# A change to a kernel

A Trainium2 kernel in raw Bass for eight cores. Each change is traced through the code before it is run; then its result is given, and at the end why.

## The inputs

From the reference program:

~~~python
kernel_name = 'mk_xattn_seq_d2_seqx_r8_94ce6d'
~~~

The reference program's inputs, by name, type and shape, before any split over the cores:

~~~text
x: float32 [4, 256, 256]
ctx_2048: float32 [4, 256, 256]
mask_BxS2_bf1: bool [4, 256]
L0_xattn_Wq: float32 [256, 256]
L0_xattn_Wk: float32 [256, 256]
L0_xattn_Wv: float32 [256, 256]
L0_xattn_Wo: float32 [256, 256]
L0_xattn_ln_gamma: float32 [256]
L0_xattn_ln_beta: float32 [256]
L0_xattn_gate: float32 [1]
L1_xattn_ln1_scale: float32 [256]
L1_xattn_ln1_offset: float32 [256]
L1_xattn_wq1: float32 [256, 2048]
L1_xattn_bq1: float32 [2048]
L1_xattn_wk1: float32 [256, 2048]
L1_xattn_bk1: float32 [2048]
L1_xattn_wv1: float32 [256, 2048]
L1_xattn_bv1: float32 [2048]
L1_xattn_wo1: float32 [2048, 256]
L1_xattn_bo1: float32 [256]
L1_xattn_bias_k1: float32 [1, 1, 16, 128]
L1_xattn_bias_v1: float32 [1, 1, 16, 128]
L1_xattn_ln2_scale: float32 [256]
L1_xattn_ln2_offset: float32 [256]
L1_xattn_wq2: float32 [256, 2048]
L1_xattn_bq2: float32 [2048]
L1_xattn_wk2: float32 [256, 2048]
L1_xattn_bk2: float32 [2048]
L1_xattn_wv2: float32 [256, 2048]
L1_xattn_bv2: float32 [2048]
L1_xattn_wo2: float32 [2048, 256]
L1_xattn_bo2: float32 [256]
L1_xattn_bias_k2: float32 [1, 1, 16, 128]
L1_xattn_bias_v2: float32 [1, 1, 16, 128]
L1_xattn_ln_mlp_scale: float32 [256]
L1_xattn_ln_mlp_offset: float32 [256]
L1_xattn_w_fc1: float32 [256, 1024]
L1_xattn_b_fc1: float32 [1024]
L1_xattn_w_fc2: float32 [1024, 256]
L1_xattn_b_fc2: float32 [256]
~~~

## The kernel

This version passes the check below. Parts that the changes do not touch are left out, as marked.

~~~python
from contextlib import ExitStack
import numpy as np
import concourse.bass as bass
from concourse import mybir
from concourse.alu_op_type import AluOpType as ALU
ACT = mybir.ActivationFunctionType
F32 = mybir.dt.float32
F32R = mybir.dt.float32r
U8 = mybir.dt.uint8
AX_X = mybir.AxisListType.X
P = 128
CORES = 8
BATCH, SEQ, HID = 4, 256, 256
QH = BATCH * SEQ // CORES // P
assert QH == 1
KT = HID // P
TT = SEQ // P
HEADS = 16
EPS = 1e-5
HD0 = HID // HEADS
SLOT0 = 32
HT0 = P // HD0
# ... lines 23 to 26 left out
LAYERS = 2
HD = 128
SCALE = float(HD) ** -0.5
QUAD = 4
QW = QUAD * HD
QUADS = LAYERS * HEADS // QUAD
LQ = HEADS // QUAD
PAIRS = LAYERS * HEADS // 2
LP = HEADS // 2
TOK = SEQ + 1
KW = SEQ + 2
FF = 1024
FT = FF // P
WARM_UP = 10
VSLOTS = 4
PT_SLOTS = 4
WSLOTS = 2
W2_AT, W2_PARTS = 10, 4
C_LN = 0
NORMS = 4
C_GATE = C_LN + NORMS * 2 * KT
C_B1 = C_GATE + 1
C_OWN = C_B1 + FT
C_BQ = C_OWN + G0_PAIR
C_BK = C_BQ + LAYERS * HEADS
C_BIASK = C_BK + LAYERS * HEADS
C_BIASV = C_BIASK + LAYERS * HEADS
C_END = C_BIASV + LAYERS * HEADS
G0 = HEADS // 2
V, K, Q, A = "V", "K", "Q", "A"
GATED_FILL = {1: [(V, 0, 0)], 2: [(V, 0, 1)], 3: [(K, 0)], 4: [(K, 1)], 5: [(V, 1, 0)], 6: [(V, 1, 1)], 7: [(K, 2)],
              8: [(K, 3)], 9: [(V, 2, 0)]}
END_FILL = [
# ... lines 60 to 63 left out
STEP_FILL = {
# ... lines 65 to 67 left out
BETA_AT = {2: -8, 3: -5, 4: 0, 5: 1, 6: 7, 7: 9}
GATED_AT = -(G0 + 3)
ACT_HI = {-12: [(V, 0, 0), (V, 0, 1)], -11: [(K, 0, 0)], -10: [(K, 0, 1)], -9: [(V, 1, 0)], -8: [(V, 1, 1)],
# ... lines 71 to 75 left out
POOL_LO = {-12: [(V, 0, 1)], -11: [(K, 0, 0)], -10: [(K, 0, 1)], -9: [(V, 1, 0)],
# ... lines 77 to 95 left out
RING = projection_order()
RING_AT = {item: i for i, item in enumerate(RING)}
RING_BANKS = 3
def build_program(nc, x_rows, x_t, ctx_rows, ctx_t, mask_rows, cols, ident_in, w0q, w0k, w0v, w0o,
                  wv, wk, wq, wo, bv_rows, out_rows, w1, w2, out):
    with ExitStack() as ctx:
        def sb(name, shape, dt=F32, on=ctx):
            return on.enter_context(nc.sbuf_tensor(name, shape, dt))
        def sem(name):
            return ctx.enter_context(nc.semaphore(name))
        sc = ctx.enter_context(nc.psum_tensor("sc", [P, 2, 512], F32))
        pt_ps = ctx.enter_context(nc.psum_tensor("pt_ps", [P, 512], F32))
        a_ps = ctx.enter_context(nc.psum_tensor("a_ps", [P, 512], F32))
        o_ps = ctx.enter_context(nc.psum_tensor("o_ps", [P, 512], F32))
        ring = [ctx.enter_context(nc.psum_tensor(f"ring{i}", [P, 512], F32)) for i in range(RING_BANKS)]
        def ring_bank(item):
            return ring[RING_AT[item] % RING_BANKS]
        prm = sb("prm", [P, C_END])
        ident = sb("ident", [P, P])
        x = sb("x", [P, HID])
        xb = sb("xb", [P, HID])
        xn = sb("xn", [P, HID])
        zero, eps = sb("zero", [P, P]), sb("eps", [P, 1])
        hT = sb("hT", [P, KT, P])
        rows_b = sb("rows_b", [P, LAYERS + 1, HID])
        ln_st, ln_mv = sb("ln_st", [P, TT, 6]), sb("ln_mv", [P, TT, 2])
        ln_sd, ln_rstd = sb("ln_sd", [P, TT]), sb("ln_rstd", [P, TT])
        ct_raw = sb("ct_raw", [P, KT, SEQ])
        ctxH, ctxL = sb("ctxH", [P, KT, SEQ], F32R), sb("ctxL", [P, KT, SEQ], F32R)
        unread = sb("unread", [P, 2 * NORMS])
        told = sb("told", [P, 2])
        nb, sm, rs = sb("nb", [P, 2, 2]), sb("sm", [P, 2, 2]), sb("rs", [P, 2, 2])
        pr = sb("pr", [P, 2, 2, KW])
        pt = sb("pt", [P, PT_SLOTS, 512])
        wv_raw, wk_raw, wq_raw = [sb(n, [P, 2, KT * QW]) for n in ("wv_raw", "wk_raw", "wq_raw")]
        wo_raw = sb("wo_raw", [P, QUAD * HID])
        wvH, wvL = sb("wvH", [P, WSLOTS, KT, QW], F32R), sb("wvL", [P, WSLOTS, KT, QW], F32R)
        wkH, wkL = sb("wkH", [P, WSLOTS, KT, QW], F32R), sb("wkL", [P, WSLOTS, KT, QW], F32R)
        woH, woL = sb("woH", [P, 2, QUAD, HID], F32R), sb("woL", [P, 2, QUAD, HID], F32R)
        bv_s, beta_s = sb("bv_s", [QUADS, 2, QW]), sb("beta_s", [QUADS, QW])
        beta = sb("beta", [P, 2, QW])
        beta_rows = nc.dram_tensor("beta_rows", (QUADS, QW), F32).ap()
        kb_d = sb("kb_d", [P, LAYERS * HEADS])
        kb_s = sb("kb_s", [P, LAYERS * HEADS])
        kbH, kbL = sb("kbH", [P, LAYERS * HEADS], F32R), sb("kbL", [P, LAYERS * HEADS], F32R)
        qH, qL = sb("qH", [P, 2, 2, P], F32R), sb("qL", [P, 2, 2, P], F32R)
        kH, kL = sb("kH", [P, VSLOTS, QUAD, KW], F32R), sb("kL", [P, VSLOTS, QUAD, KW], F32R)
        v = sb("v", [P, VSLOTS, TT, QW])
        a_last = sb("a_last", [P, 2, P])
# ... lines 145 to 160 left out
        w1_s = sb("w1_s", [P, KT, FF])
        w2_s, w2H, w2L = sb("w2_s", [P, FT, HID]), sb("w2H", [P, FT, HID], F32R), sb("w2L", [P, FT, HID], F32R)
        gel = wq_raw[:, 0].rearrange("p (f q) -> p f q", q=P)
        gelH, gelL = [t[:, 0].rearrange("p k (f q) -> p (k f) q", q=P) for t in (wvH, wvL)]
        res = sb("res", [P, HID])
        d_crows = [sem(f"d_crows{t}") for t in range(TT)]
        d_xt, d_w0q, d_prm, d_ident, d_w0k, d_w0v, d_w0o = [
            sem("d_" + n) for n in ("xt", "w0q", "prm", "ident", "w0k", "w0v", "w0o")]
        d_ct, d_mask, d_x, d_rows, d_w1, d_w2, d_out = [
            sem("d_" + n) for n in ("ct", "mask", "x", "rows", "w1", "w2", "out")]
        d_wv, d_wk, d_wq, d_beta = [[sem(f"d_{n}{i}") for i in range(2)] for n in ("wv", "wk", "wq", "beta")]
        d_bv, d_rows_out = sem("d_bv"), sem("d_rows_out")
        d_wo = [sem(f"d_wo{h}") for h in range(2)]
        c_hi, c_lo = sem("c_hi"), sem("c_lo")
        wv_hi, wv_lo, wk_hi, wk_lo = [
            [sem(f"{n}{i}") for i in range(WSLOTS)] for n in ("wv_hi", "wv_lo", "wk_hi", "wk_lo")]
        wo_hi, wo_lo = sem("wo_hi"), sem("wo_lo")
        beta_done, kb_diff, kb_scaled, kb_hi, kb_lo, kb_in = [
            sem(n) for n in ("beta_done", "kb_diff", "kb_scaled", "kb_hi", "kb_lo", "kb_in")]
        ln_stat, ln_agg, ln_dev, ln_rs, ln_xn, ln_tr, ln_aff = [
            sem(n) for n in ("ln_stat", "ln_agg", "ln_dev", "ln_rs", "ln_xn", "ln_tr", "ln_aff")]
        consts = sem("consts")
        q0_mm, q0m_hi, q0m_lo, k0_mm, k0_hi, k0_lo, v0_mm, v0_zero, v0_cp = [
            sem(n) for n in ("q0_mm", "q0m_hi", "q0m_lo", "k0_mm", "k0_hi", "k0_lo",
                             "v0_mm", "v0_zero", "v0_cp")]
        mask_s, mask_ready, gate_t, a0_cp, o0_mm = [
            sem(n) for n in ("mask_s", "mask_ready", "gate_t", "a0_cp", "o0_mm")]
        s_mm, s_max, s_exp, s_rs, s_norm, t_mm, pt_cp, pv_mm = [
            sem(n) for n in ("s_mm", "s_max", "s_exp", "s_rs", "s_norm", "t_mm", "pt_cp", "pv_mm")]
        a_hi, a_lo, o_mm, x_add, xb_add = [sem(n) for n in ("a_hi", "a_lo", "o_mm", "x_add", "xb_add")]
        q_mm, q_hi, q_lo, k_mm, k_hi, k_lo, v_mm, v_add = [
            sem(n) for n in ("q_mm", "q_hi", "q_lo", "k_mm", "k_hi", "k_lo", "v_mm", "v_add")]
        f1_mm, f1_gelu, w2_hi, w2_lo, gel_hi, gel_lo, f2_mm, f2_add = [
            sem(n) for n in ("f1_mm", "f1_gelu", "w2_hi", "w2_lo", "gel_hi", "gel_lo", "f2_mm", "f2_add")]
        as_f32 = lambda ap: ap.bitcast(F32)
        def w2_part(tile, i):
            f = FT // W2_PARTS
            return tile[:, i * f:(i + 1) * f, :]
        def context_bank(kt):
            return (ring_bank("LN0"), pt_ps)[kt]
        def gated_head(k, h):
            return k // 2 * HG0 + k % 2 + 2 * h
        def three_passes(pe, dst, lhs, rhs, first, last):
            pe.matmul(dst, lhs[0], rhs[0], start=first, stop=False)
            pe.matmul(dst, lhs[0], rhs[1], start=False, stop=False)
            return pe.matmul(dst, lhs[1], rhs[0], start=False, stop=last)
# ... lines 207 to 220 left out
        def split_count(n, halves):
            return n // WSLOTS * 2 + halves
        def heads_bank(p, h):
            hh = h if p == PAIRS - 1 else p % 2 * 2 + h
            return (ring_bank((A, p)) if p == PAIRS - 1 else a_ps)[:, hh * P:(hh + 1) * P]
        def half(ap, h):
            return ap[:, h * 512:(h + 1) * 512]
        def flat(ap):
            return ap.rearrange("p a b -> p (a b)")
        block = ctx.enter_context(nc.Block())
        @block.sync
        def _(sp):
            def load_wv(n):
                if n >= 2:
                    sp.wait_ge(wv_hi[(n - 2) % WSLOTS], split_count(n - 2, 2))
                    sp.wait_ge(wv_lo[(n - 2) % WSLOTS], split_count(n - 2, 2))
                sp.dma_start(wv_raw[:, n % 2, :], wv[n]).then_inc(d_wv[n % 2], 16)
            def load_wk(n):
                if n >= 2:
                    sp.wait_ge(wk_hi[(n - 2) % WSLOTS], split_count(n - 2, 2))
                    sp.wait_ge(wk_lo[(n - 2) % WSLOTS], split_count(n - 2, 2))
                sp.dma_start(wk_raw[:, n % 2, :], wk[n]).then_inc(d_wk[n % 2], 16)
            def load_beta(n):
                if n >= 2:
                    sp.wait_ge(v_add, TT * (n - 2) + TT)
                if n == 0:
                    sp.wait_ge(d_rows_out, 16)
                src = beta_rows[n]
                sp.dma_start(beta[:, n % 2, :], bass.AP(tensor=src.tensor, offset=src.offset,
                                                        ap=[[0, P], [1, QW]])).then_inc(d_beta[n % 2], 16)
            def load_wq(n):
                if n >= 2:
                    sp.wait_ge(q_mm, 2 * (n - 2) + 2)
                sp.dma_start(wq_raw[:, n % 2, :], wq[n]).then_inc(d_wq[n % 2], 16)
            def load_wo(n, h):
                if n >= 1:
                    sp.wait_ge(wo_hi, 2 * n + h - 1)
                    sp.wait_ge(wo_lo, 2 * n + h - 1)
                sp.dma_start(half(wo_raw, h), half(wo[n], h)).then_inc(d_wo[h], 16)
            def load_w1():
                sp.wait_ge(x_add, 1)
                sp.dma_start(flat(w1_s[:, :, :]), w1).then_inc(d_w1, 16)
            def load_w2():
                sp.wait_ge(x_add, 1)
                sp.dma_start(flat(w2_s[:, :, :]), w2).then_inc(d_w2, 16)
            for t in range(TT):
                sp.dma_start(c_rows[:, t, :], ctx_rows[:, t * HID:(t + 1) * HID]).then_inc(d_crows[t], 16)
            sp.dma_start(ident[:, :], ident_in).then_inc(d_ident, 16)
            sp.dma_start(flat(bv_s[:, :, :]), bv_rows).then_inc(d_bv, 16)
            sp.dma_start(prm[:, :], cols).then_inc(d_prm, 16)
            sp.dma_start(flat(xt_raw[:, :, :]), x_t).then_inc(d_xt, 16)
            sp.dma_start(flat(w0q_s[:, :, :]), w0q).then_inc(d_w0q, 16)
            sp.dma_start(flat(w0k_s[:, :, :]), w0k).then_inc(d_w0k, 16)
            sp.dma_start(mask8[:, :], mask_rows).then_inc(d_mask, 16)
            sp.dma_start(flat(w0v_s[:, :, :]), w0v).then_inc(d_w0v, 16)
            sp.dma_start(flat(ct_raw[:, :, :]), ctx_t).then_inc(d_ct, 16)
            sp.wait_ge(beta_done, 1)
            sp.dma_start(beta_rows, beta_s[:, :]).then_inc(d_rows_out, 16)
            load_wv(0)
            load_wk(0)
            load_wv(1)
            load_beta(0)
            load_wk(1)
            load_beta(1)
            sp.dma_start(flat(w0o_s[:, :, :]), w0o).then_inc(d_w0o, 16)
            sp.dma_start(x[:, :], x_rows).then_inc(d_x, 16)
            sp.dma_start(flat(rows_b[:, :, :]), bass.AP(tensor=out_rows.tensor, offset=out_rows.offset,
                                                        ap=[[0, P], [1, (LAYERS + 1) * HID]])).then_inc(d_rows, 16)
            done_at = {item[:2]: step for step in sorted(POOL_LO) for item in POOL_LO[step]}
            later = [(2 * (n - 1) + h, load_wo, n, h) for n in range(1, QUADS) for h in range(2)]
            for n in range(2, QUADS):
                later += [(done_at[V, n - 2], load_wv, n), (BETA_AT[n], load_beta, n),
                          (done_at[K, n - 2], load_wk, n), (2 * (n - 2) - 1, load_wq, n)]
            later += [(-8, load_wq, 0), (-6, load_wq, 1), (-5, load_wo, 0, 0), (-5, load_wo, 0, 1)]
            later += [(5, load_w2), (7, load_w1)]
            for step, load, *quad in sorted(later, key=lambda entry: entry[0]):
                load(*quad)
            sp.wait_ge(f2_add, 1)
            sp.dma_start(out, res[:, :]).then_inc(d_out, 16)
            sp.wait_ge(d_out, 16)
        @block.tensor
        def _(pe):
            def take_bank(item):
                i = RING_AT[item]
                if i >= RING_BANKS:
                    pe.wait_ge(*released(RING[i - RING_BANKS]))
                return ring_bank(item)
            def norm_transposes(i):
                pe.wait_ge(ln_xn, TT + i)
                for kt in range(KT):
                    mm = pe.transpose(pt_ps[:, kt * P:(kt + 1) * P], xn[:, kt * P:(kt + 1) * P], ident[:, :])
                mm.then_inc(ln_tr, 1)
            def project_v(n, tt):
                dst = take_bank((V, n, tt))
                pe.wait_ge(wv_lo[n % WSLOTS], split_count(n, 2))
                for kt in range(KT):
                    t = slice(tt * P, (tt + 1) * P)
                    w = n % WSLOTS
                    mm = three_passes(pe, dst[:, :], (ctxH[:, kt, t], ctxL[:, kt, t]),
                                      (wvH[:, w, kt, :], wvL[:, w, kt, :]), kt == 0, kt == KT - 1)
                mm.then_inc(v_mm, 1)
            def project_k(p):
                dst = take_bank((K, p))
                n = p // 2
                pe.wait_ge(wk_lo[n % WSLOTS], split_count(n, 2))
                for h in range(2):
                    for kt in range(KT):
                        c = (p % 2 * 2 + h) * HD
                        mm = three_passes(pe, dst[:, h * SEQ:(h + 1) * SEQ],
                                          (wkH[:, n % WSLOTS, kt, c:c + HD], wkL[:, n % WSLOTS, kt, c:c + HD]),
                                          (ctxH[:, kt, :], ctxL[:, kt, :]), kt == 0, kt == KT - 1)
                mm.then_inc(k_mm, 1)
            def project_q(p):
                dst = take_bank((Q, p))
                n = p // 2
                pe.wait_ge(d_wq[n % 2], 16 * (n // 2 + 1))
                pe.wait_ge(ln_aff, KT * (p // LP + 2))
                for h in range(2):
                    for kt in range(KT):
                        c = kt * QW + (p % 2 * 2 + h) * HD
                        mm = pe.matmul(dst[:, h * P:(h + 1) * P], wq_raw[:, n % 2, c:c + HD], hT[:, kt, :],
                                       start=kt == 0, stop=kt == KT - 1)
                mm.then_inc(q_mm, 1)
            def fill(items):
                for item in items:
                    if item[0] == V:
                        project_v(*item[1:])
                    else:
                        project_k(*item[1:])
            def keep_warm(products):
                for _ in range(products):
                    pe.matmul(sc[:, 0, 0:P], zero[:, :], zero[:, :], start=True, stop=True)
            pe.wait_ge(consts, 1)
            keep_warm(WARM_UP)
            pe.wait_ge(d_ident, 16)
            for tt in range(TT):
                pe.wait_ge(ln_xn, tt + 1)
                for kt in range(KT):
                    mm = pe.transpose(context_bank(kt)[:, tt * P:(tt + 1) * P], c_n[:, tt, kt * P:(kt + 1) * P],
                                      ident[:, :])
            mm.then_inc(ln_tr, 1)
            pe.wait_ge(d_xt, 16)
            pe.wait_ge(d_w0q, 16)
# ... lines 364 to 368 left out
            def gated_keys(t):
                if t == 0:
                    pe.wait_ge(d_w0k, 16)
                    pe.wait_ge(ln_aff, KT)
                else:
                    pe.wait_ge(k0_lo, t)
                for kt in range(KT):
                    mm = pe.matmul(ring_bank("K0")[:, t * SEQ:(t + 1) * SEQ], w0k_s[:, kt, t * P:(t + 1) * P],
                                   anT[:, kt, :], start=kt == 0, stop=kt == KT - 1)
                mm.then_inc(k0_mm, 1)
            def gated_rows():
                dst = a_ps
                pe.wait_ge(d_w0v, 16)
                for tt in range(TT):
                    for kt in range(KT):
                        mm = pe.matmul(dst[:, tt * HID:(tt + 1) * HID], anT[:, kt, tt * P:(tt + 1) * P],
                                       w0v_s[:, kt, :], start=kt == 0, stop=kt == KT - 1)
                mm.then_inc(v0_mm, 1)
            def transposes(s):
                pe.wait_ge(s_norm, s + 1)
                if s >= 1:
                    pe.wait_ge(pt_cp, s)
                for h in range(2):
                    for tt in range(TT):
                        c = (h * TT + tt) * P
                        mm = pe.transpose(pt_ps[:, c:c + P], pr[:, s % 2, h, tt * P:(tt + 1) * P], ident[:, :])
                mm.then_inc(t_mm, 1)
# ... lines 396 to 423 left out
            def gated_output(g):
                if g == 0:
                    pe.wait_ge(d_w0o, 16)
                pe.wait_ge(a0_cp, g + 1)
                mm = pe.matmul(o_ps[:, 0:HID], a0[:, g, :], w0o_s[:, g, :], start=g == 0, stop=g == NG0 - 1)
                if g == NG0 - 1:
                    mm.then_inc(o0_mm, 1)
# ... lines 431 to 462 left out
            def values(p):
                n = p // 2
                pe.wait_ge(pt_cp, G0 + p + 1)
                pe.wait_ge(v_add, TT * n + TT)
                if p == 0:
                    pe.wait_ge(a0_cp, NG0)
# ... lines 469 to 472 left out
                for h in range(2):
                    hh = p % 2 * 2 + h
                    for tt in range(TT):
                        mm = pe.matmul(heads_bank(p, h), v[:, n % VSLOTS, tt, hh * HD:(hh + 1) * HD],
                                       pt[:, (G0 + p) % PT_SLOTS, (h * TT + tt) * P:(h * TT + tt + 1) * P],
                                       start=tt == 0, stop=tt == TT - 1)
                mm.then_inc(pv_mm, 1)
            def output(p):
                n = p // 2
                if p == PAIRS - 1:
                    pe.wait_ge(a_hi, 2 * PAIRS)
                    pe.wait_ge(d_wo[1], 16 * QUADS)
                    for h in range(2):
                        mm = pe.matmul(o_ps[:, 0:HID], a_last[:, h, :], wo_raw[:, (2 + h) * HID:(3 + h) * HID],
                                       start=False, stop=h == 1)
                    mm.then_inc(o_mm, 1)
                    return
                pe.wait_ge(a_lo, 2 * p + 2)
                pe.wait_ge(wo_lo, 2 * n + 1 + p % 2)
                if p % LP == 0:
                    pe.wait_ge(x_add, p // LP + 1)
                for h in range(2):
                    hh = p % 2 * 2 + h
                    mm = three_passes(pe, o_ps[:, 0:HID], (aH[:, p % 2, h, :], aL[:, p % 2, h, :]),
                                      (woH[:, n % 2, hh, :], woL[:, n % 2, hh, :]),
                                      p % LP == 0 and h == 0, p % LP == LP - 1 and h == 1)
                mm.then_inc(o_mm, 1)
# ... lines 500 to 532 left out
            output(p - 3)
            pe.wait_ge(xb_add, LAYERS)
            pe.matmul(o_ps[:, 0:HID], ident[:, :], xb[:, :], start=False, stop=False)
            transposes(G0 + p)
            values(p - 1)
            output(p - 2)
            values(p)
            output(p - 1)
            output(p)
            keep_warm(9)
            norm_transposes(NORMS - 1)
            keep_warm(4)
            pe.wait_ge(d_w1, 16)
            for i in range(FT // 2):
                dst = take_bank(("F", i))
                for j in range(2):
                    f = 2 * i + j
                    for kt in range(KT):
                        if f == 0:
                            pe.wait_ge(ln_aff, KT * (NORMS - 1) + kt + 1)
                        mm = pe.matmul(dst[:, j * P:(j + 1) * P], w1_s[:, kt, f * P:(f + 1) * P], hT[:, kt, :],
                                       start=kt == 0, stop=kt == KT - 1)
                mm.then_inc(f1_mm, 1)
            pe.wait_ge(w2_lo, W2_PARTS)
            pe.wait_ge(xb_add, LAYERS + 1)
            for f in range(FT):
                pe.wait_ge(gel_lo, f // 2 + 1)
                mm = three_passes(pe, o_ps[:, 0:HID], (gelH[:, f, :], gelL[:, f, :]), (w2H[:, f, :], w2L[:, f, :]),
                                  f == 0, f == FT - 1)
            mm.then_inc(f2_mm, 1)
        @block.scalar
        def _(act):
            def norm_affine(i, kt, dst, src):
                act.wait_ge(ln_tr, i + 1)
                c = C_LN + i * 2 * KT + kt
                act.activation(dst, src, ACT.Identity, bias=prm[:, c + KT:c + KT + 1],
                               scale=prm[:, c:c + 1]).then_inc(ln_aff, 1)
            def gated_keys_hi(t):
                act.wait_ge(k0_mm, t + 1)
                act.activation(k0H[:, t, :], ring_bank("K0")[:, t * SEQ:(t + 1) * SEQ], ACT.Copy).then_inc(k0_hi, 1)
            def load_table(func, i):
                act.activation(unread[:, i:i + 1], eps[:, :], func)
            def norm_deviation(i):
                tiles = TT if i == 0 else 1
                act.wait_ge(ln_agg, TT + i)
                act.activation(ln_sd[:, 0:tiles], ln_mv[:, 0:tiles, 1], ACT.Sqrt,
                               bias=eps[:, :]).then_inc(ln_dev, 1)
            def splits_hi(step):
                for kind, n, h in ACT_HI.get(step, []):
                    raw, hi, loaded, done, used = {
                        V: (wv_raw, wvH, d_wv, wv_hi, v_mm), K: (wk_raw, wkH, d_wk, wk_hi, k_mm)}[kind]
                    act.wait_ge(loaded[n % 2], 16 * (n // 2 + 1))
                    if n >= WSLOTS:
                        act.wait_ge(used, 2 * (n - WSLOTS) + 2)
                    act.activation(half(flat(hi[:, n % WSLOTS]), h), half(raw[:, n % 2, :], h),
                                   ACT.Copy).then_inc(done[n % WSLOTS], 1)
            def exponentials(s, src, scale, width):
                act.wait_ge(s_max, s + 1)
                if s >= 2:
                    act.wait_ge(t_mm, s - 1)
                    act.wait_ge(s_rs, s - 1)
                for h in range(2):
                    e = act.activation(pr[:, s % 2, h, 0:width], src[:, h, 0:width], ACT.Exp,
                                       bias=nb[:, s % 2, h:h + 1], scale=scale, accum_out=sm[:, s % 2, h:h + 1])
                e.then_inc(s_exp, 1)
            def copy_transposed(s):
                act.wait_ge(t_mm, s + 1)
                if s >= PT_SLOTS:
                    act.wait_ge(pv_mm, s - PT_SLOTS + 1)
                act.activation(pt[:, s % PT_SLOTS, :], pt_ps[:, :], ACT.Copy).then_inc(pt_cp, 1)
            def key_hi(p):
                act.wait_ge(k_mm, p + 1)
                n = p // 2
                if n >= VSLOTS:
                    act.wait_ge(s_mm, G0 + 2 * (n - VSLOTS) + 2)
                act.activation(kH[:, n % VSLOTS, p % 2 * 2:p % 2 * 2 + 2, 0:SEQ],
                               ring_bank((K, p))[:, :].rearrange("p (h t) -> p h t", h=2),
                               ACT.Copy, scale=SCALE).then_inc(k_hi, 1)
            def query_hi(p):
                act.wait_ge(q_mm, p + 1)
                if p >= 2:
                    act.wait_ge(s_mm, G0 + p - 1)
                for h in range(2):
                    c = C_BQ + 2 * p + h
                    act.activation(qH[:, p % 2, h, :], ring_bank((Q, p))[:, h * P:(h + 1) * P], ACT.Identity,
                                   bias=prm[:, c:c + 1]).then_inc(q_hi, 1)
            def values_hi(p):
                act.wait_ge(pv_mm, G0 + p + 1)
                if p >= 2:
                    act.wait_ge(o_mm, p - 1)
                for h in range(2):
                    c = C_BIASV + 2 * p + h
                    dst = aH[:, p % 2, h, :] if p < PAIRS - 1 else a_last[:, h, :]
                    act.activation(dst, heads_bank(p, h), ACT.Identity, bias=prm[:, c:c + 1]).then_inc(a_hi, 1)
            def fill_hi(items):
                for item in items:
                    if item[0] == K:
                        key_hi(item[1])
            act.wait_ge(consts, 2)
            load_table(ACT.Sqrt, 0)
            norm_deviation(0)
            load_table(ACT.Exp, 1)
            act.wait_ge(d_prm, 16)
            act.activation(prm[:, C_GATE:C_GATE + 1], prm[:, C_GATE:C_GATE + 1], ACT.Tanh).then_inc(gate_t, 1)
            act.wait_ge(kb_scaled, 1)
            act.activation(kbH[:, :], kb_s[:, :], ACT.Copy).then_inc(kb_hi, 1)
# ... lines 639 to 644 left out
            for k in range(G0 + 3):
                if k >= 4 and k % 2 == 0:
                    g = (k - 4) // 2
                    act.wait_ge(pv_mm, k - 2)
                    act.activation(a0[:, g, :], a_ps[:, g * P:(g + 1) * P], ACT.Copy).then_inc(a0_cp, 1)
                if 2 <= k < G0 + 2:
                    copy_transposed(k - 2)
# ... lines 652 to 685 left out
            exponentials(G0 + p - 1, sc, 1.0, TOK)
            values_hi(p - 2)
            copy_transposed(G0 + p - 1)
            exponentials(G0 + p, sc, 1.0, TOK)
            copy_transposed(G0 + p)
            values_hi(p - 1)
            values_hi(p)
            load_table(ACT.Sqrt, 2 * NORMS - 2)
            norm_deviation(NORMS - 1)
            load_table(ACT.Gelu, 2 * NORMS - 1)
            for f in range(FT):
                act.wait_ge(f1_mm, f // 2 + 1)
                act.activation(gel[:, f, :], ring_bank(("F", f // 2))[:, f % 2 * P:(f % 2 + 1) * P], ACT.Gelu,
                               bias=prm[:, C_B1 + f:C_B1 + f + 1]).then_inc(f1_gelu, 1)
        @block.vector
        def _(dve):
            def norm(i, srcs, dsts, done):
                for t, src in enumerate(srcs):
                    if i == 0:
                        dve.wait_ge(d_crows[t], 16)
                    dve.bn_stats(ln_st[:, t, :], src).then_inc(ln_stat, 1)
                dve.wait_ge(ln_stat, done + len(srcs))
                for t in range(len(srcs)):
                    dve.bn_aggr(ln_mv[:, t, :], ln_st[:, t, :]).then_inc(ln_agg, 1)
                t = len(srcs)
                dve.wait_ge(ln_dev, i + 1)
                dve.reciprocal(ln_rstd[:, 0:t], ln_sd[:, 0:t]).then_inc(ln_rs, 1)
                dve.wait_ge(ln_rs, i + 1)
                for t, (src, dst) in enumerate(zip(srcs, dsts)):
                    dve.tensor_scalar(dst, src, ln_mv[:, t, 0:1], ln_rstd[:, t:t + 1],
                                      ALU.subtract, ALU.mult).then_inc(ln_xn, 1)
            def maxima(p):
                s = G0 + p
                dve.wait_ge(s_mm, s + 1)
                dve.wait_ge(s_exp, s - 1)
                dve.tensor_reduce(nb[:, s % 2, :], sc[:, :, 0:TOK], AX_X, ALU.max, negate=True).then_inc(s_max, 1)
            def normalise(s):
                dve.wait_ge(s_exp, s + 1)
                dve.reciprocal(rs[:, s % 2, :], sm[:, s % 2, :]).then_inc(s_rs, 1)
                dve.wait_ge(s_rs, s + 1)
                for h in range(2):
                    t = dve.tensor_scalar(pr[:, s % 2, h, 0:SEQ], pr[:, s % 2, h, 0:SEQ],
                                          rs[:, s % 2, h:h + 1], None, ALU.mult, ALU.add, accum_out=told[:, h:h + 1])
                t.then_inc(s_norm, 1)
            def value_add(n, tt):
                dve.wait_ge(v_mm, TT * n + tt + 1)
                dve.wait_ge(d_beta[n % 2], 16 * (n // 2 + 1))
                if n >= VSLOTS:
                    dve.wait_ge(pv_mm, G0 + 2 * (n - VSLOTS) + 2)
                dve.tensor_tensor(v[:, n % VSLOTS, tt, :], ring_bank((V, n, tt))[:, :], beta[:, n % 2, :],
                                  ALU.add).then_inc(v_add, 1)
            def key_lo(p):
                n = p // 2
                dve.wait_ge(k_hi, p + 1)
                hh = p % 2 * 2
                dve.scalar_tensor_tensor(kL[:, n % VSLOTS, hh:hh + 2, 0:SEQ],
                                         ring_bank((K, p))[:, :].rearrange("p (h t) -> p h t", h=2), SCALE,
                                         as_f32(kH[:, n % VSLOTS, hh:hh + 2, 0:SEQ]),
                                         ALU.mult, ALU.subtract).then_inc(k_lo, 1)
            def query_lo(p):
                dve.wait_ge(q_hi, 2 * p + 2)
                for h in range(2):
                    c = C_BQ + 2 * p + h
                    dve.scalar_tensor_tensor(qL[:, p % 2, h, :], ring_bank((Q, p))[:, h * P:(h + 1) * P],
                                             prm[:, c:c + 1], as_f32(qH[:, p % 2, h, :]),
                                             ALU.add, ALU.subtract).then_inc(q_lo, 1)
            def values_lo(p):
                dve.wait_ge(a_hi, 2 * p + 2)
                for h in range(2):
                    c, hh = C_BIASV + 2 * p + h, p % 2 * 2 + h
                    dve.scalar_tensor_tensor(aL[:, p % 2, h, :], a_ps[:, hh * P:(hh + 1) * P], prm[:, c:c + 1],
                                             as_f32(aH[:, p % 2, h, :]), ALU.add, ALU.subtract).then_inc(a_lo, 1)
            def split_wo_hi(n, h):
                dve.wait_ge(d_wo[h], 16 * (n + 1))
                if n >= 2:
                    dve.wait_ge(o_mm, 2 * (n - 2) + 2)
                dve.tensor_copy(half(flat(woH[:, n % 2]), h), half(wo_raw[:, :], h)).then_inc(wo_hi, 1)
            def fill_lo(items):
                for item in items:
                    if item[0] == V:
                        value_add(*item[1:])
                    else:
                        key_lo(item[1])
            def mask_queries():
                src = ring_bank("Q0")[:, 0:KT * P]
                for i in range(G0_PAIR):
                    dve.tensor_scalar(q0mH[:, i, :], src, prm[:, C_OWN + i:C_OWN + i + 1], None,
                                      ALU.mult).then_inc(q0m_hi, 1)
                for i in range(G0_PAIR):
                    dve.wait_ge(q0m_hi, i + 1)
                    dve.scalar_tensor_tensor(q0mL[:, i, :], src, prm[:, C_OWN + i:C_OWN + i + 1],
                                             as_f32(q0mH[:, i, :]), ALU.mult, ALU.subtract).then_inc(q0m_lo, 1)
            def gated_keys_lo(t):
                dve.wait_ge(k0_hi, t + 1)
                dve.tensor_tensor(k0L[:, t, :], ring_bank("K0")[:, t * SEQ:(t + 1) * SEQ], as_f32(k0H[:, t, :]),
                                  ALU.subtract).then_inc(k0_lo, 1)
            def gated_values_copy():
                dve.wait_ge(v0_zero, 1)
                dve.wait_ge(v0_mm, 1)
                dve.tensor_copy(v0p[:, :, :, 0:HD0].rearrange("p t h d -> p (t h) d"),
                                a_ps[:, :].rearrange("p (n d) -> p n d", d=HD0)).then_inc(v0_cp, 1)
            def gated_maxima(k):
                dve.wait_ge(s_mm, k + 1)
                if k >= 2:
                    dve.wait_ge(s_exp, k - 1)
                for h in range(2):
                    t = dve.tensor_tensor_reduce(
                        out=s0[:, k % 2, h, :], in0=sc[:, h, 0:SEQ], in1=maskb[:, :],
                        scale=-1.0, scalar=3.0e38, op0=ALU.add, op1=ALU.min, accum_out=nb[:, k % 2, h:h + 1])
                t.then_inc(s_max, 1)
            dve.memset(zero[:, :], 0.0).then_inc(consts, 1)
            dve.memset(eps[:, :], EPS).then_inc(consts, 1)
            norm(0, [c_rows[:, t, :] for t in range(TT)], [c_n[:, t, :] for t in range(TT)], 0)
            dve.wait_ge(d_prm, 16)
            dve.wait_ge(ln_tr, 1)
            dve.tensor_scalar(anT[:, 1, :], context_bank(1)[:, 0:SEQ], prm[:, C_LN + 1:C_LN + 2],
                              prm[:, C_LN + KT + 1:C_LN + KT + 2], ALU.mult, ALU.add).then_inc(ln_aff, 1)
            dve.wait_ge(q0_mm, 1)
            mask_queries()
# ... lines 805 to 807 left out
            dve.wait_ge(mask_s, 1)
            dve.tensor_scalar(maskb[:, :], maskb[:, :], 1.0, 3.0e38, ALU.subtract, ALU.mult).then_inc(mask_s, 1)
            dve.wait_ge(mask_s, 2)
            dve.tensor_scalar(maskb[:, :], maskb[:, :], 10.0, None, ALU.mult).then_inc(mask_ready, 1)
            dve.wait_ge(mask_ready, 1)
            gated_maxima(0)
            dve.wait_ge(wv_hi[0], 1)
            dve.tensor_tensor(half(flat(wvL[:, 0]), 0), half(wv_raw[:, 0, :], 0), as_f32(half(flat(wvH[:, 0]), 0)),
                              ALU.subtract).then_inc(wv_lo[0], 1)
            gated_values_copy()
            for k in range(G0):
# ... lines 819 to 830 left out
            for l in range(LAYERS):
                first, last = l * LP, (l + 1) * LP - 1
                if l == 0:
                    dve.wait_ge(o0_mm, 1)
                    dve.scalar_tensor_tensor(x[:, :], o_ps[:, 0:HID], prm[:, C_GATE:C_GATE + 1], x[:, :],
                                             ALU.mult, ALU.add).then_inc(x_add, 1)
                else:
                    dve.wait_ge(o_mm, l * LP)
                    dve.wait_ge(xb_add, l)
                    dve.tensor_tensor(x[:, :], o_ps[:, 0:HID], xb[:, :], ALU.add).then_inc(x_add, 1)
                dve.wait_ge(x_add, l + 1)
                norm(l + 1, [x[:, :]], [xn[:, :]], TT + l)
# ... lines 843 to 869 left out
            split_wo_hi((p - 1) // 2, (p - 1) % 2)
            normalise(G0 + p - 1)
            maxima(p)
            fill_lo(STEP_FILL[p - 1])
            values_lo(p - 2)
            normalise(G0 + p)
            fill_lo(STEP_FILL[p])
            values_lo(p - 1)
            dve.wait_ge(o_mm, LAYERS * LP)
            norm(NORMS - 1, [o_ps[:, 0:HID]], [xn[:, :]], TT + LAYERS)
            dve.wait_ge(ln_tr, NORMS)
            c = C_LN + (NORMS - 1) * 2 * KT
            for kt in range(KT):
                dve.tensor_scalar(hT[:, kt, :], pt_ps[:, kt * P:(kt + 1) * P],
                                  prm[:, c + kt:c + kt + 1], prm[:, c + KT + kt:c + KT + kt + 1],
                                  ALU.mult, ALU.add).then_inc(ln_aff, 1)
            dve.tensor_tensor(xb[:, :], o_ps[:, 0:HID], rows_b[:, LAYERS, :], ALU.add).then_inc(xb_add, 1)
            for i in range(FT // 2):
                f = slice(2 * i, 2 * i + 2)
                dve.wait_ge(f1_gelu, 2 * i + 2)
                dve.tensor_copy(gelH[:, f, :], gel[:, f, :]).then_inc(gel_hi, 1)
                dve.wait_ge(gel_hi, i + 1)
                dve.tensor_tensor(gelL[:, f, :], gel[:, f, :], as_f32(gelH[:, f, :]), ALU.subtract).then_inc(gel_lo, 1)
            dve.wait_ge(xb_add, LAYERS + 1)
            dve.wait_ge(f2_mm, 1)
            dve.tensor_tensor(res[:, :], o_ps[:, 0:HID], xb[:, :], ALU.add).then_inc(f2_add, 1)
        @block.gpsimd
        def _(pool):
            def key_bias(n):
                if n >= VSLOTS:
                    pool.wait_ge(s_mm, G0 + 2 * (n - VSLOTS) + 2)
                for dst, src in ((kH, kbH), (kL, kbL)):
                    t = pool.tensor_scalar(dst[:, n % VSLOTS, :, SEQ:KW],
                                           as_f32(src[:, n * QUAD:(n + 1) * QUAD]).unsqueeze(2).to_broadcast(
                                               [P, QUAD, KW - SEQ]), 1.0, 1.0, ALU.mult, ALU.mult)
                t.then_inc(kb_in, 1)
            def splits_lo(step):
                for kind, n, h in POOL_LO.get(step, []):
                    raw, hi, lo, ready, done = {
                        V: (wv_raw, wvH, wvL, wv_hi, wv_lo), K: (wk_raw, wkH, wkL, wk_hi, wk_lo)}[kind]
                    pool.wait_ge(ready[n % WSLOTS], split_count(n, h + 1))
                    pool.tensor_tensor(half(flat(lo[:, n % WSLOTS]), h), half(raw[:, n % 2, :], h),
                                       as_f32(half(flat(hi[:, n % WSLOTS]), h)),
                                       ALU.subtract).then_inc(done[n % WSLOTS], 1)
            def split_wo_lo(n, h):
                pool.wait_ge(wo_hi, 2 * n + h + 1)
                if n >= 2:
                    pool.wait_ge(o_mm, 2 * (n - 2) + 2)
                pool.tensor_tensor(half(flat(woL[:, n % 2]), h), half(wo_raw[:, :], h),
                                   as_f32(half(flat(woH[:, n % 2]), h)), ALU.subtract).then_inc(wo_lo, 1)
            pool.memset(v0p[:, :, :, :], 0.0).then_inc(v0_zero, 1)
            pool.wait_ge(d_bv, 16)
            pool.tensor_tensor(beta_s[:, :], bv_s[:, 0, :], bv_s[:, 1, :], ALU.subtract).then_inc(beta_done, 1)
            pool.wait_ge(d_prm, 16)
            pool.tensor_tensor(kb_d[:, :], prm[:, C_BIASK:C_BIASK + LAYERS * HEADS],
                               prm[:, C_BK:C_BK + LAYERS * HEADS], ALU.subtract).then_inc(kb_diff, 1)
            pool.wait_ge(kb_diff, 1)
            pool.tensor_scalar(kb_s[:, :], kb_d[:, :], SCALE, 1.0, ALU.mult, ALU.mult).then_inc(kb_scaled, 1)
            pool.wait_ge(kb_hi, 1)
            pool.tensor_tensor(kbL[:, :], kb_s[:, :], as_f32(kbH[:, :]), ALU.subtract).then_inc(kb_lo, 1)
            pool.wait_ge(c_hi, KT)
            pool.tensor_tensor(ctxL[:, :, :], ct_raw[:, :, :], as_f32(ctxH[:, :, :]), ALU.subtract).then_inc(c_lo, 1)
            splits_lo(GATED_AT - 1)
            for k in range(-GATED_AT):
                splits_lo(GATED_AT + k)
                if k == 2:
                    pool.wait_ge(kb_lo, 1)
                    for n in range(VSLOTS):
                        key_bias(n)
            pool.wait_ge(d_rows, 16)
            for l in range(LAYERS):
                for p in range(l * LP, (l + 1) * LP):
                    if p < PAIRS - 1:
                        split_wo_lo(p // 2, p % 2)
                    if p % LP == 0:
                        pool.wait_ge(x_add, l + 1)
                        pool.tensor_tensor(xb[:, :], x[:, :], rows_b[:, l, :], ALU.add).then_inc(xb_add, 1)
                    splits_lo(p)
                    if W2_AT <= p < W2_AT + W2_PARTS:
                        i = p - W2_AT
                        pool.wait_ge(w2_hi, i + 1)
                        pool.tensor_tensor(w2_part(w2L, i), w2_part(w2_s, i), as_f32(w2_part(w2H, i)),
                                           ALU.subtract).then_inc(w2_lo, 1)
                    if p % 2 == 1 and VSLOTS <= p // 2 + VSLOTS < QUADS:
                        key_bias(p // 2 + VSLOTS)
def _by_partition(a):
    n = a.shape[0] // P
    return a.reshape(n, P, a.shape[1]).transpose(1, 0, 2).reshape(P, -1)
# ... lines 958 to 975 left out
    def quads(name):
        w = np.stack(layer(name)).reshape(LAYERS, KT, P, LQ, QW)
        return w.transpose(0, 3, 2, 1, 4).reshape(QUADS, P, KT * QW)
    wo = np.stack(layer("wo")).reshape(LAYERS, LQ, QUAD, HD, HID).transpose(0, 1, 3, 2, 4).reshape(QUADS, P, -1)
# ... lines 980 to 998 left out
def kernel(**inputs):
    import concourse.bacc as bacc
    from concourse.bass_utils import run_bass_kernel_spmd
    nc = bacc.Bacc("TRN2", target_bir_lowering=False, num_devices=CORES)
    maps = _layout(inputs)
    args = {name: nc.dram_tensor(name, a.shape, mybir.dt.from_np(a.dtype), kind="ExternalInput").ap()
            for name, a in maps[0].items()}
    out = nc.dram_tensor("out", (P, HID), F32, kind="ExternalOutput").ap()
    build_program(nc, **args, out=out)
    r = run_bass_kernel_spmd(nc, maps, core_ids=list(range(CORES)))
    return np.stack([r.results[c]["out"] for c in range(CORES)]).reshape(BATCH, SEQ, HID)
~~~

## The check

Each version is built for the chip and then run in the instruction-level simulator with its race detector on. The run must end, and the outputs must be finite and agree with the reference within bounds. A version can fail by a data race, a semaphore race, a deadlock, NaN or inf, wrong values, a read of memory that it has not written, or a refusal by the build. The simulator fills memory that was never written with NaN and refuses most reads of bytes that still belong to an earlier tile.

## Change 1, to the kernel above

~~~diff
--- before.py
+++ after.py
@@ -128,7 +128,7 @@
         pr = sb("pr", [P, 2, 2, KW])
         pt = sb("pt", [P, PT_SLOTS, 512])
         wv_raw, wk_raw, wq_raw = [sb(n, [P, 2, KT * QW]) for n in ("wv_raw", "wk_raw", "wq_raw")]
-        wo_raw = sb("wo_raw", [P, QUAD * HID])
+        wo_raw = sb("wo_raw", [P, 2, QUAD * HID])
         wvH, wvL = sb("wvH", [P, WSLOTS, KT, QW], F32R), sb("wvL", [P, WSLOTS, KT, QW], F32R)
         wkH, wkL = sb("wkH", [P, WSLOTS, KT, QW], F32R), sb("wkL", [P, WSLOTS, KT, QW], F32R)
         woH, woL = sb("woH", [P, 2, QUAD, HID], F32R), sb("woL", [P, 2, QUAD, HID], F32R)
@@ -179,7 +179,7 @@
             sem(n) for n in ("beta_done", "kb_diff", "kb_scaled", "kb_hi", "kb_lo", "kb_in")]
         ln_stat, ln_agg, ln_dev, ln_rs, ln_xn, ln_tr, ln_aff = [
             sem(n) for n in ("ln_stat", "ln_agg", "ln_dev", "ln_rs", "ln_xn", "ln_tr", "ln_aff")]
-        consts = sem("consts")
+        consts, last_aff = sem("consts"), sem("last_aff")
         q0_mm, q0m_hi, q0m_lo, k0_mm, k0_hi, k0_lo, v0_mm, v0_zero, v0_cp = [
             sem(n) for n in ("q0_mm", "q0m_hi", "q0m_lo", "k0_mm", "k0_hi", "k0_lo",
                              "v0_mm", "v0_zero", "v0_cp")]
@@ -253,10 +253,10 @@
                     sp.wait_ge(q_mm, 2 * (n - 2) + 2)
                 sp.dma_start(wq_raw[:, n % 2, :], wq[n]).then_inc(d_wq[n % 2], 16)
             def load_wo(n, h):
-                if n >= 1:
-                    sp.wait_ge(wo_hi, 2 * n + h - 1)
-                    sp.wait_ge(wo_lo, 2 * n + h - 1)
-                sp.dma_start(half(wo_raw, h), half(wo[n], h)).then_inc(d_wo[h], 16)
+                if n >= 2:
+                    sp.wait_ge(wo_hi, 2 * (n - 2) + h + 1)
+                    sp.wait_ge(wo_lo, 2 * (n - 2) + h + 1)
+                sp.dma_start(half(wo_raw[:, n % 2], h), half(wo[n], h)).then_inc(d_wo[h], 16)
             def load_w1():
                 sp.wait_ge(x_add, 1)
                 sp.dma_start(flat(w1_s[:, :, :]), w1).then_inc(d_w1, 16)
@@ -287,7 +287,7 @@
             sp.dma_start(flat(rows_b[:, :, :]), bass.AP(tensor=out_rows.tensor, offset=out_rows.offset,
                                                         ap=[[0, P], [1, (LAYERS + 1) * HID]])).then_inc(d_rows, 16)
             done_at = {item[:2]: step for step in sorted(POOL_LO) for item in POOL_LO[step]}
-            later = [(2 * (n - 1) + h, load_wo, n, h) for n in range(1, QUADS) for h in range(2)]
+            later = [(max(2 * (n - 2) + h, n + h - 2), load_wo, n, h) for n in range(1, QUADS) for h in range(2)]
             for n in range(2, QUADS):
                 later += [(done_at[V, n - 2], load_wv, n), (BETA_AT[n], load_beta, n),
                           (done_at[K, n - 2], load_wk, n), (2 * (n - 2) - 1, load_wq, n)]
@@ -310,6 +310,11 @@
                 for kt in range(KT):
                     mm = pe.transpose(pt_ps[:, kt * P:(kt + 1) * P], xn[:, kt * P:(kt + 1) * P], ident[:, :])
                 mm.then_inc(ln_tr, 1)
+            def last_transposes():
+                for kt in range(KT):
+                    pe.wait_ge(ln_xn, TT + NORMS - 1 + kt)
+                    pe.transpose(pt_ps[:, kt * P:(kt + 1) * P], xn[:, kt * P:(kt + 1) * P],
+                                 ident[:, :]).then_inc(ln_tr, 1)
             def project_v(n, tt):
                 dst = take_bank((V, n, tt))
                 pe.wait_ge(wv_lo[n % WSLOTS], split_count(n, 2))
@@ -483,7 +488,7 @@
                     pe.wait_ge(a_hi, 2 * PAIRS)
                     pe.wait_ge(d_wo[1], 16 * QUADS)
                     for h in range(2):
-                        mm = pe.matmul(o_ps[:, 0:HID], a_last[:, h, :], wo_raw[:, (2 + h) * HID:(3 + h) * HID],
+                        mm = pe.matmul(o_ps[:, 0:HID], a_last[:, h, :], wo_raw[:, n % 2, (2 + h) * HID:(3 + h) * HID],
                                        start=False, stop=h == 1)
                     mm.then_inc(o_mm, 1)
                     return
@@ -540,19 +545,23 @@
             output(p - 1)
             output(p)
             keep_warm(9)
-            norm_transposes(NORMS - 1)
-            keep_warm(4)
+            last_transposes()
+            keep_warm(2)
             pe.wait_ge(d_w1, 16)
-            for i in range(FT // 2):
-                dst = take_bank(("F", i))
-                for j in range(2):
-                    f = 2 * i + j
-                    for kt in range(KT):
-                        if f == 0:
-                            pe.wait_ge(ln_aff, KT * (NORMS - 1) + kt + 1)
-                        mm = pe.matmul(dst[:, j * P:(j + 1) * P], w1_s[:, kt, f * P:(f + 1) * P], hT[:, kt, :],
-                                       start=kt == 0, stop=kt == KT - 1)
-                mm.then_inc(f1_mm, 1)
+            first_two = [(0, 0), (2, 0), (0, 1), (2, 1)]
+            for f, kt in first_two + [(f, kt) for f in (1, 3, 4, 5, 6, 7) for kt in range(KT)]:
+                i, j = f // 2, f % 2
+                if j == 0 and kt == 0:
+                    take_bank(("F", i))
+                if f == 0:
+                    if kt == 0:
+                        pe.wait_ge(ln_aff, KT * (NORMS - 1) + 1)
+                    else:
+                        pe.wait_ge(last_aff, 1)
+                mm = pe.matmul(ring_bank(("F", i))[:, j * P:(j + 1) * P], w1_s[:, kt, f * P:(f + 1) * P], hT[:, kt, :],
+                               start=kt == 0, stop=kt == KT - 1)
+                if j == 1 and kt == KT - 1:
+                    mm.then_inc(f1_mm, 1)
             pe.wait_ge(w2_lo, W2_PARTS)
             pe.wait_ge(xb_add, LAYERS + 1)
             for f in range(FT):
@@ -692,6 +701,7 @@
             values_hi(p)
             load_table(ACT.Sqrt, 2 * NORMS - 2)
             norm_deviation(NORMS - 1)
+            norm_affine(NORMS - 1, 0, hT[:, 0, :], pt_ps[:, 0:P])
             load_table(ACT.Gelu, 2 * NORMS - 1)
             for f in range(FT):
                 act.wait_ge(f1_mm, f // 2 + 1)
@@ -699,7 +709,7 @@
                                bias=prm[:, C_B1 + f:C_B1 + f + 1]).then_inc(f1_gelu, 1)
         @block.vector
         def _(dve):
-            def norm(i, srcs, dsts, done):
+            def norm(i, srcs, dsts, done, parts=1):
                 for t, src in enumerate(srcs):
                     if i == 0:
                         dve.wait_ge(d_crows[t], 16)
@@ -711,9 +721,11 @@
                 dve.wait_ge(ln_dev, i + 1)
                 dve.reciprocal(ln_rstd[:, 0:t], ln_sd[:, 0:t]).then_inc(ln_rs, 1)
                 dve.wait_ge(ln_rs, i + 1)
+                w = HID // parts
                 for t, (src, dst) in enumerate(zip(srcs, dsts)):
-                    dve.tensor_scalar(dst, src, ln_mv[:, t, 0:1], ln_rstd[:, t:t + 1],
-                                      ALU.subtract, ALU.mult).then_inc(ln_xn, 1)
+                    for c in range(parts):
+                        dve.tensor_scalar(dst[:, c * w:(c + 1) * w], src[:, c * w:(c + 1) * w], ln_mv[:, t, 0:1],
+                                          ln_rstd[:, t:t + 1], ALU.subtract, ALU.mult).then_inc(ln_xn, 1)
             def maxima(p):
                 s = G0 + p
                 dve.wait_ge(s_mm, s + 1)
@@ -759,7 +771,7 @@
                 dve.wait_ge(d_wo[h], 16 * (n + 1))
                 if n >= 2:
                     dve.wait_ge(o_mm, 2 * (n - 2) + 2)
-                dve.tensor_copy(half(flat(woH[:, n % 2]), h), half(wo_raw[:, :], h)).then_inc(wo_hi, 1)
+                dve.tensor_copy(half(flat(woH[:, n % 2]), h), half(wo_raw[:, n % 2], h)).then_inc(wo_hi, 1)
             def fill_lo(items):
                 for item in items:
                     if item[0] == V:
@@ -876,13 +888,11 @@
             fill_lo(STEP_FILL[p])
             values_lo(p - 1)
             dve.wait_ge(o_mm, LAYERS * LP)
-            norm(NORMS - 1, [o_ps[:, 0:HID]], [xn[:, :]], TT + LAYERS)
-            dve.wait_ge(ln_tr, NORMS)
-            c = C_LN + (NORMS - 1) * 2 * KT
-            for kt in range(KT):
-                dve.tensor_scalar(hT[:, kt, :], pt_ps[:, kt * P:(kt + 1) * P],
-                                  prm[:, c + kt:c + kt + 1], prm[:, c + KT + kt:c + KT + kt + 1],
-                                  ALU.mult, ALU.add).then_inc(ln_aff, 1)
+            norm(NORMS - 1, [o_ps[:, 0:HID]], [xn[:, :]], TT + LAYERS, KT)
+            dve.wait_ge(ln_tr, NORMS + 1)
+            c = C_LN + (NORMS - 1) * 2 * KT + 1
+            dve.tensor_scalar(hT[:, 1, :], pt_ps[:, P:2 * P], prm[:, c:c + 1], prm[:, c + KT:c + KT + 1],
+                              ALU.mult, ALU.add).then_inc(last_aff, 1)
             dve.tensor_tensor(xb[:, :], o_ps[:, 0:HID], rows_b[:, LAYERS, :], ALU.add).then_inc(xb_add, 1)
             for i in range(FT // 2):
                 f = slice(2 * i, 2 * i + 2)
@@ -915,7 +925,7 @@
                 pool.wait_ge(wo_hi, 2 * n + h + 1)
                 if n >= 2:
                     pool.wait_ge(o_mm, 2 * (n - 2) + 2)
-                pool.tensor_tensor(half(flat(woL[:, n % 2]), h), half(wo_raw[:, :], h),
+                pool.tensor_tensor(half(flat(woL[:, n % 2]), h), half(wo_raw[:, n % 2], h),
                                    as_f32(half(flat(woH[:, n % 2]), h)), ALU.subtract).then_inc(wo_lo, 1)
             pool.memset(v0p[:, :, :, :], 0.0).then_inc(v0_zero, 1)
             pool.wait_ge(d_bv, 16)
~~~

### Trace

1. Hunks in order.
- `wo_raw` becomes `[P, 2, QUAD * HID]`, two slots.
- Semaphore `last_aff` is new.
- `load_wo` waits for quad n-2 instead of n-1 and writes slot n % 2. It still increments `d_wo[h]`.
- The `later` steps for `load_wo` move earlier.
- `last_transposes` waits and increments once per kt on `pt_ps`.
- The tail of `output` reads `wo_raw[:, n % 2, ...]`.
- The FF1 loop is reordered over the `("F", i)` ring banks and waits on `last_aff`.
- ACT gains `norm_affine(NORMS - 1, 0, ...)`.
- `norm` gains `parts`.
- `split_wo_hi` and `split_wo_lo` index the slot.
- The DVE tail writes only `hT[:, 1, :]`.

2. Space. `wo_raw` grows by 4 x 256 x 4 = 4096 bytes per partition. The total cannot be formed because lines 145 to 160 are left out. Nothing printed shows an overflow.

3. Shapes. `wo_raw[:, n % 2]` is [P, 1024], and `half` takes 512 columns of it, the same as `half(wo[n], h)`. The DVE copy and the Pool subtract have SBUF operands that start at partition 0. For p = 15, n = 7 and the slot is 1; columns (2+h)*256 lie in half 1. Load (7, 1) is covered by `pe.wait_ge(d_wo[1], 16 * QUADS)`, which is 128 and also the total of all increments. That read has its data.

4. Is slot reuse safe? Load (2, 0) overwrites slot 0 half 0. It waits `wo_hi >= 1` and `wo_lo >= 1`, which are the splits of (0, 0). Load (7, 1) waits for both at 2*5+1+1 = 12, the splits through (5, 1). The splits run in order (0,0), (0,1), (1,0) and so on, so these counts fit. The last quad's half 1 is read only by PE and no later load touches it. The write-after-read closes.

5. Can several loads be in flight on one `d_wo[h]`? In the old code load (n, h) waited for `wo_hi >= 2n+h-1`, the split of (n-1, h), and that split itself waited for `d_wo[h] >= 16n`. Each increment of load n therefore followed the full count of load n-1. In the new code n = 1 has no wait at all, since the guard is `if n >= 2`.

6. By hand for h = 0. Load (0, 0) is issued at step -5. Load (1, 0) has step max(-2, -1) = -1. Between them SP runs loads at steps -5 to -1, such as `load_beta(3)`, which waits `v_add >= 4`, and `load_wv`, which waits on the weight splits. None of these names `d_wo[0]` or `wo_hi`. DVE is the printed waiter on `d_wo[0]`, in `split_wo_hi`: `dve.wait_ge(d_wo[h], 16 * (n + 1))`. Its early calls are in lines left out (843 to 869). The printed tail call `split_wo_hi((p - 1) // 2, (p - 1) % 2)` puts pair index 14 at step 14, so the split of (0, 0) appears to sit near step 0, after the `v_add` of step -5. No printed line orders load (0, 0)'s completion before load (1, 0)'s issue.

7. A middle trip does not depend on that guess as much. Load (3, 0) has step max(2, 1) = 2 and waits `wo_hi >= 3`, the split of (1, 0). That split waits for `d_wo[0] >= 32`, the count of loads 0 and 1. Load (2, 0) was issued at step 0 and needs `d_wo[0] >= 48`, but the split that waits for 48 is number 5 of `wo_hi`, later than the 3 that SP required. Loads (2, 0) and (3, 0) can both be in flight. The last trip is the same: load (7, 0) waits `wo_hi >= 11`, the split of (5, 0), with (6, 0) unconfirmed.

8. What does the count then mean? "DMA: Bandwidth & Descriptors" in the Trainium skill says the up to 16 engines that a DMA uses each post their own +1, that completion is not FIFO per issuing engine, and that two in-flight DMAs sharing a semaphore let a wait pass before the earlier one has landed. So `dve.wait_ge(d_wo[0], 48)` can be met by part of load (2, 0) plus part of load (3, 0). Different increments can meet one wait. By contrast, `d_wv`, `d_wk`, `d_wq` and `d_beta` are split by n % 2 to match their two slots, while `d_wo` is split only by h.

9. Last norm counts. `ln_xn` reaches 4 before it, and the two parts make it 5 and 6. `last_transposes` waits 2+3+kt, which is 5 and 6. `ln_tr` goes 3 to 4 to 5. ACT waits 4 and DVE waits `NORMS + 1` = 5. `ln_aff` goes 6 to 7, and PE waits 2*3+1 = 7. `last_aff` reaches 1. ACT's `norm_affine` comes before `load_table(ACT.Gelu, ...)` and PE's wait depends on no Gelu result, so there is no cycle.

10. Bank of `pt_ps`. ACT starts reading `pt_ps[:, 0:P]` at `ln_tr >= 4`. PE's second transpose writes `pt_ps[:, P:2 * P]`, gated only by `ln_xn >= 6`. The [P, 512] fp32 tensor is one 2 KiB bank, and both use all partitions. Nothing orders the two. The PSUM page of the Trainium skill calls any two engines on one bank and quadrant at once a collision, even at disjoint columns. DVE at `ln_tr >= 5` may also read the bank beside ACT. This is a second fault, of the data-race kind, met at the very end.

11. FF1 order. f = 0 and f = 2 lie in banks F0 and F1, so interleaving their groups clears no other group's bits. f = 1 starts in F0 after f = 0 has ended, and f = 3 likewise in F1. F3 is taken at f = 6, after `f1_mm` has counted F0 at f = 1. `released` is left out, but ACT can progress on F0 by then. `f1_mm` is incremented at f = 1, 3, 5, 7, in the order ACT expects. This part holds.

12. Weighing. Two faults stand. The shared `d_wo[h]` with two loads in flight is met first, in the layer loop at the latest and probably around load (1, 0). The unordered `pt_ps` accesses come only in the final norm and depend on timing. The forecast is a semaphore race on `d_wo`, with the bank conflict as the alternative if same-queue DMA increments are taken as ordered.

Verdict before the run: it fails with a semaphore race (chance of passing: 12 in 100).

### Result

The version failed with a semaphore race.

~~~text
SemaphoreRace: DVE (I-2094) waits for semaphore $126 d_wo0 >= 16, which can be met by SP (I-99) (incremented it to 16) and also by SP (I-104) (incremented it to 32): on hardware the wait may pass after either.
~~~

## Trying a fix

Steps 6 and 8 found this. SP's I-99 and I-104 are loads (0, 0) and (1, 0), both adding 16 to `d_wo0`; DVE's I-2094 waits for 16. Each of the two slots gets its own semaphore per half here, because the old wait restored before `load_wo` would give up the earlier prefetch.

~~~diff
--- before.py
+++ after.py
@@ -171,5 +171,5 @@
         d_wv, d_wk, d_wq, d_beta = [[sem(f"d_{n}{i}") for i in range(2)] for n in ("wv", "wk", "wq", "beta")]
         d_bv, d_rows_out = sem("d_bv"), sem("d_rows_out")
-        d_wo = [sem(f"d_wo{h}") for h in range(2)]
+        d_wo = [[sem(f"d_wo{i}_{h}") for h in range(2)] for i in range(2)]
         c_hi, c_lo = sem("c_hi"), sem("c_lo")
         wv_hi, wv_lo, wk_hi, wk_lo = [
@@ -257,5 +257,5 @@
                     sp.wait_ge(wo_hi, 2 * (n - 2) + h + 1)
                     sp.wait_ge(wo_lo, 2 * (n - 2) + h + 1)
-                sp.dma_start(half(wo_raw[:, n % 2], h), half(wo[n], h)).then_inc(d_wo[h], 16)
+                sp.dma_start(half(wo_raw[:, n % 2], h), half(wo[n], h)).then_inc(d_wo[n % 2][h], 16)
             def load_w1():
                 sp.wait_ge(x_add, 1)
@@ -487,5 +487,5 @@
                 if p == PAIRS - 1:
                     pe.wait_ge(a_hi, 2 * PAIRS)
-                    pe.wait_ge(d_wo[1], 16 * QUADS)
+                    pe.wait_ge(d_wo[n % 2][1], 16 * (n // 2 + 1))
                     for h in range(2):
                         mm = pe.matmul(o_ps[:, 0:HID], a_last[:, h, :], wo_raw[:, n % 2, (2 + h) * HID:(3 + h) * HID],
@@ -769,5 +769,5 @@
                                              as_f32(aH[:, p % 2, h, :]), ALU.add, ALU.subtract).then_inc(a_lo, 1)
             def split_wo_hi(n, h):
-                dve.wait_ge(d_wo[h], 16 * (n + 1))
+                dve.wait_ge(d_wo[n % 2][h], 16 * (n // 2 + 1))
                 if n >= 2:
                     dve.wait_ge(o_mm, 2 * (n - 2) + 2)
~~~

Load (n, h) now shares its semaphore only with (n-2, h) and others of its slot. Its `wo_hi` wait covers the split of (n-2, h), which waited for that load's full count, so one load is in flight per semaphore. PE's last wait becomes 64, from four loads. Two semaphores are added. The main risk is step 10: ACT reads `pt_ps` while PE writes other columns of the same bank. The bytes are disjoint, so a check by bytes passes, but one by bank fails. Chance of passing: 74 in 100.

The patched version failed with a data race.

~~~text
PsumBankConflict: PSUM bank conflict (core 0): Activation READ(pt_ps) and the earlier PE WRITE(pt_ps) both use PSUM bank 2, partitions 0-31, and nothing orders them: the earlier instruction is PE instruction #826 and engine Activation is only synchronized with PE instructions through #825. Two engines may not access one 2048-byte PSUM bank within the same 32-partition quadrant at the same time, reads included and whether or not their bytes overlap (here partitions 0-127 on PE and 0-127 on Activation): the bank is one single-ported RAM per partition and the hardware does not arbitrate. On trn2 the NEFF runs to completion and NRT reports TRAINIUM_NC_ERROR_TYPE_PSUM_COLLISION (NRT_EXEC_COMPLETED_WITH_ERR, code 1004), a colliding read can return corrupted data and a colliding Activation or DVE write is mostly dropped; measured for every pairing of a PE write, an Activation read or write and a DVE read or write in one block, clean across quadrants and across banks. Order the two with a semaphore wait, or put them on different banks. (neuron-cc's scheduler fences such pairs, in a pass conc
~~~

### A second try, on top of the first

The first fault is gone; the bank conflict of step 10, which it hid, now shows. The cut message names an Activation read and an earlier PE write of `pt_ps`, bank 2: PE #826, with Activation synchronised only through #825. These are likely the two transposes of `last_transposes`. The first raises `ln_tr` from 3 to 4, and `norm_affine(NORMS - 1, 0, ...)` waits for 4, while the second still writes columns P to 2P. DVE's affine, released at 5, is likewise unordered against ACT's read. Change 1 set this off by splitting the count per transpose and the affines between engines. Either order or separate banks would cure both pairs; a wait for 5 in ACT would lose the early start and leave ACT against DVE. `a_ps` is free: its last printed reader is `values_lo(p - 1)`, and `output(p - 1)` waited for its 30 counts of `a_lo`.

~~~diff
--- before.py
+++ after.py
@@ -314,5 +314,5 @@
                 for kt in range(KT):
                     pe.wait_ge(ln_xn, TT + NORMS - 1 + kt)
-                    pe.transpose(pt_ps[:, kt * P:(kt + 1) * P], xn[:, kt * P:(kt + 1) * P],
+                    pe.transpose((pt_ps, a_ps)[kt][:, kt * P:(kt + 1) * P], xn[:, kt * P:(kt + 1) * P],
                                  ident[:, :]).then_inc(ln_tr, 1)
             def project_v(n, tt):
@@ -892,5 +892,5 @@
             dve.wait_ge(ln_tr, NORMS + 1)
             c = C_LN + (NORMS - 1) * 2 * KT + 1
-            dve.tensor_scalar(hT[:, 1, :], pt_ps[:, P:2 * P], prm[:, c:c + 1], prm[:, c + KT:c + KT + 1],
+            dve.tensor_scalar(hT[:, 1, :], a_ps[:, P:2 * P], prm[:, c:c + 1], prm[:, c + KT:c + KT + 1],
                               ALU.mult, ALU.add).then_inc(last_aff, 1)
             dve.tensor_tensor(xb[:, :], o_ps[:, 0:HID], rows_b[:, LAYERS, :], ALU.add).then_inc(xb_add, 1)
~~~

ACT reads `pt_ps` and DVE reads `a_ps`, each after the transpose that filled it, so neither shares a bank with the other or with PE. ACT's read of `a_ps` in `values_hi(p - 1)` precedes the `a_lo` counts that PE awaited, and pair p uses a ring bank. No PSUM is added and no count changes. What remains is a conflict in the reordered FF1 loop, whose `released` is left out; its banks are handed over by `f1_mm` and look sound. Chance of passing: 88 in 100.

The patched version passed the check.

The run confirms the two patches together: no race or bank conflict is left that the check reports; the patched version was not run on a chip. They cure both faults and keep the two-slot prefetch, the split transposes and ACT's early affine. The price is two more semaphores and the use of `a_ps` in the last norm. The second run reached the `pt_ps` conflict, so it bears out the `d_wo` split as well. That `a_ps` is free rests on printed lines.

## Why change 1 failed

The rule that decides the first fault is in the message and in the Trainium skill's "DMA: Bandwidth & Descriptors": with two DMAs in flight on one semaphore, the later one's early engine completions can fill the earlier one's count. In the first kernel, `if n >= 1:` with `2 * n + h - 1` protected load (1, 0): it waited for the split of (0, 0), which had already passed its wait for 16. A chip could split stale or partly landed `wo_raw`; not run.

The second fault falls under the rule of the PSUM page of the Trainium skill: two engines may not access one bank in one quadrant at once, reads included and disjoint columns too. Before the change `mm.then_inc(ln_tr, 1)` came only after both transposes, and both last affines ran on DVE behind `dve.wait_ge(ln_tr, NORMS)`, so neither PE nor ACT could meet that read in the bank. If the two accesses meet on a chip, the run ends with a collision error, and the read can return wrong data.

The trace in hindsight. The verdict was right. Steps 5, 7 and 8 decided the first fault: step 5 found the missing wait at n = 1, and step 8 gave the rule. Step 10 found the second, which the second run reported once the first was gone.

Step 6 is false in "Between them SP runs loads at steps -5 to -1, such as `load_beta(3)`". Both have step -5, the beta entry is added to `later` first, and the sort is stable, so `load_beta(3)` precedes load (0, 0). Its `v_add >= 4` cannot separate the two loads. The time of the split of (0, 0) in that step was a guess over left-out lines; the result settles that the wait for 16 was open to the second increment.

Step 12 lets the bank conflict "depend on timing". Whether the accesses meet on a chip does, but the check reports them because nothing orders them.

Step 9's `ln_aff` base of 6 and step 11's bank release rest partly on left-out lines; the patched version kept both and passed.

To carry over. When a staging buffer gains a second slot and its load waits are relaxed from quad n-1 to n-2, check that each load's increment is still ordered after every wait that does not count it, or after the increments which that wait counts. A semaphore per slot is one way to get this. Test the first unguarded load (n = 1) against the first consumer's wait. When one count for a PSUM bank is split so that a reader starts early, give each part its own bank, or order the accesses of different engines that share a bank and a quadrant.
